# A change to a kernel

A Trainium2 kernel in Tile for eight cores. Each change is traced through the code before it is run; then its result is given, and at the end why.

## The inputs

From the reference program:

~~~python
kernel_name = 'mk_flamingo_gated_d1_seqx_r8_8a0301'
~~~

The reference program's inputs, by name, type and shape, before any split over the cores:

~~~text
x: bfloat16 [128, 64, 128]
ctx_1024: bfloat16 [128, 64, 128]
g_xattn: bfloat16 [1]
g_ffn: bfloat16 [1]
L0_xattn_W_q: bfloat16 [128, 128]
L0_xattn_b_q: bfloat16 [128]
L0_xattn_W_k: bfloat16 [128, 128]
L0_xattn_b_k: bfloat16 [128]
L0_xattn_W_v: bfloat16 [128, 128]
L0_xattn_b_v: bfloat16 [128]
L0_xattn_W_o: bfloat16 [128, 128]
L0_xattn_b_o: bfloat16 [128]
L0_ffn_w_red: bfloat16 [128, 16]
L0_ffn_wg: bfloat16 [8, 16]
L0_ffn_W1: bfloat16 [8, 128, 256]
L0_ffn_b1: bfloat16 [8, 256]
L0_ffn_W2: bfloat16 [8, 256, 128]
L0_ffn_b2: bfloat16 [8, 128]
~~~

## The kernel

This version passes the check below.

~~~python
from concourse import mybir, masks
from concourse.libnrt import PhysicalAddress, get_dma_mask_from_physical, logical_to_physical_core_id
AF = mybir.ActivationFunctionType
OP = mybir.AluOpType
AX = mybir.AxisListType
BF = mybir.dt.bfloat16
FH = mybir.dt.float16
F32 = mybir.dt.float32
I32 = mybir.dt.int32
ET = mybir.EngineType
def input_shard_spec():
    s = (("core_a", "core_b", "hbm"), None, None)
    return {"x": s, "ctx_1024": s}
def kernel(tc, ins, outs):
    nc = tc.nc
    V, S, P, T, SY = nc.vector, nc.scalar, nc.gpsimd, nc.tensor, nc.sync
    out = outs[0]
    A = lambda n: ins["L0_xattn_" + n]
    F = lambda n: ins["L0_ffn_" + n]
    rows = lambda h: h[:, :, :].rearrange("b s d -> (b s) d")
    of = rows(out)
    G8 = [list(range(8))]
    with tc.sbuf_pool(name="sb", bufs=1) as pool, tc.psum_pool(name="ps", bufs=1) as pp:
        n_t = [0]
        def sb(shape, dt, name=None):
            n_t[0] += 1
            return pool.tile(shape, dt, name=name or f"t{n_t[0]}")
        def psS():
            n_t[0] += 1
            return pp.tile([128, 2, 512], F32, name=f"s{n_t[0]}", tag="S", bufs=2)
        def psw(dt=F32):
            n_t[0] += 1
            return pp.tile([128, 512 if dt == F32 else 1024], dt, name=f"w{n_t[0]}", tag="w", bufs=4)
        land = [[sb([128, 4, 128], BF, f"land{c}_{r}") for r in range(8)] for c in range(2)]
        y = [sb([128, 4, 128], BF, f"y{c}") for c in range(2)]
        x_sb = sb([128, 2, 4, 128], BF, "x_sb")
        c_sb = sb([128, 2, 4, 128], BF, "c_sb")
        tok = lambda h, hf: rows(h)[hf * 512:(hf + 1) * 512, :].rearrange("(p t) d -> p t d", t=4)
        Wq, Wk, Wv, Wo = (sb([128, 128], BF, n) for n in ("Wq", "Wk", "Wv", "Wo"))
        W1 = sb([128, 8, 256], BF, "W1")
        W2 = sb([128, 8, 2, 128], BF, "W2")
        b1 = sb([8, 256], BF, "b1")
        b2 = sb([8, 128], BF, "b2")
        wred = sb([128, 16], BF, "wred")
        wg = sb([8, 16], BF, "wg")
        gg = sb([128, 2], BF, "gg")
        cols = sb([128, 3], BF, "cols")
        borow = sb([1, 128], BF, "borow")
        S.preload_act_table_set("natural_log_exp_and_others")
        cv = lambda h: h[:].rearrange("(p o) -> p o", o=1)
        bc1 = lambda h: h[:].rearrange("(a b) -> a b", a=1).to_broadcast([128, 1])
        SY.dma_start(out=x_sb[:, 0], in_=tok(ins["x"], 0))
        S.dma_start(out=c_sb[:, 0], in_=tok(ins["ctx_1024"], 0))
        SY.dma_start(out=Wq[:], in_=A("W_q")[:, :])
        S.dma_start(out=Wk[:], in_=A("W_k")[:, :])
        SY.dma_start(out=cols[:, 0:1], in_=cv(A("b_q")))
        S.dma_start(out=Wv[:], in_=A("W_v")[:, :])
        S.dma_start(out=c_sb[:, 1], in_=tok(ins["ctx_1024"], 1))
        SY.dma_start(out=x_sb[:, 1], in_=tok(ins["x"], 1))
        SY.dma_start(out=gg[:, 0:1], in_=bc1(ins["g_xattn"]))
        SY.dma_start(out=gg[:, 1:2], in_=bc1(ins["g_ffn"]))
        SY.dma_start(out=Wo[:], in_=A("W_o")[:, :])
        SY.dma_start(out=wred[:], in_=F("w_red")[:, :])
        SY.dma_start(out=wg[:], in_=F("wg")[:, :])
        SY.dma_start(out=cols[:, 1:2], in_=cv(A("b_v")))
        SY.dma_start(out=cols[:, 2:3], in_=cv(A("b_o")))
        SY.dma_start(out=borow[:], in_=A("b_o")[:].rearrange("(o p) -> o p", o=1))
        SY.dma_start(out=W1[:], in_=F("W1")[:, :, :].rearrange("e c h -> c e h"))
        SY.dma_start(out=b1[:], in_=F("b1")[:, :])
        SY.dma_start(out=W2[:], in_=F("W2")[:, :, :].rearrange("e (k h) c -> h e k c", k=2))
        SY.dma_start(out=b2[:], in_=F("b2")[:, :])
        R128 = 128 ** 0.5
        E128 = 128e-5
        idb = sb([128, 128], BF, "idb")
        idh = sb([128, 128], FH, "idh")
        idf = sb([128, 128], F32, "idf")
        cenb = sb([128, 128], BF, "cenb")
        cenf = sb([128, 128], F32, "cenf")
        V.memset(idb[:], 0.0)
        masks.make_identity(nc, idb[:], nomemset=True)
        P.tensor_copy(out=idh[:], in_=idb[:])
        P.tensor_copy(out=idf[:], in_=idb[:])
        V.tensor_scalar(out=cenb[:], in0=idb[:], scalar1=-1.0 / 128, scalar2=None, op0=OP.add)
        V.tensor_scalar(out=cenf[:], in0=idb[:], scalar1=-1.0 / 128, scalar2=None, op0=OP.add)
        pi = sb([128, 1], I32, "pi")
        P.iota(pi[:], pattern=[[0, 1]], base=0, channel_multiplier=1)
        V2 = sb([128, 16, 8, 18], FH, "V2")
        P.memset(V2[:], 0.0)
        P.memset(V2[0:64, :, :, 8:9], 1.0)
        P.memset(V2[64:128, :, :, 17:18], 1.0)
        ones = sb([1, 512], FH, "ones")
        V.memset(ones[:], 1.0)
        onec = sb([128, 1], BF, "onec")
        V.memset(onec[:], 1.0)
        epsc = sb([128, 1], F32, "epsc")
        V.memset(epsc[:], E128)
        mhalf = sb([128, 4], F32, "mhalf")
        V.memset(mhalf[:], -0.5)
        oneb = sb([1, 1], BF, "oneb")
        V.memset(oneb[:], 1.0)
        mi = sb([128, 2], I32, "mi")
        V.tensor_scalar(out=mi[:, 0:1], in0=pi[:], scalar1=4, scalar2=1, op0=OP.logical_shift_right, op1=OP.bitwise_and)
        V.tensor_scalar(out=mi[:, 1:2], in0=pi[:], scalar1=3, scalar2=1, op0=OP.logical_shift_right, op1=OP.bitwise_and)
        mf = sb([128, 2], F32, "mf")
        V.tensor_copy(out=mf[:], in_=mi[:])
        qm = sb([128, 2], F32, "qm")
        km = sb([128, 2], F32, "km")
        r8 = 8 ** -0.5
        V.tensor_scalar(out=qm[:, 0:1], in0=mf[:, 0:1], scalar1=-r8, scalar2=r8, op0=OP.mult, op1=OP.add)
        V.tensor_scalar(out=qm[:, 1:2], in0=mf[:, 0:1], scalar1=r8, scalar2=None, op0=OP.mult)
        V.tensor_scalar(out=km[:, 0:1], in0=mf[:, 1:2], scalar1=-1.0, scalar2=1.0, op0=OP.mult, op1=OP.add)
        V.tensor_copy(out=km[:, 1:2], in_=mf[:, 1:2])
        tg = sb([128, 2], F32, "tg")
        qb = sb([128, 2], F32, "qb")
        Wqc = sb([128, 128], FH, "Wqc")
        def prep0():
            w = psw()
            T.matmul(w[:, 0:128], lhsT=cenb[:], rhs=Wq[:], start=True, stop=True)
            V.tensor_scalar(out=Wqc[:], in0=w[:, 0:128], scalar1=R128, scalar2=None, op0=OP.mult)
            V.tensor_scalar(out=qb[:], in0=qm[:], scalar1=cols[:, 0:1], scalar2=None, op0=OP.mult)
        def prep():
            e = sb([128, 2], F32)
            V.tensor_scalar(out=e[:], in0=gg[:], scalar1=40.0, scalar2=None, op0=OP.min)
            S.activation(out=e[:], in_=e[:], func=AF.Exp, scale=2.0)
            V.tensor_scalar(out=e[:], in0=e[:], scalar1=1.0, scalar2=None, op0=OP.add)
            V.reciprocal(out=e[:], in_=e[:])
            V.tensor_scalar(out=tg[:], in0=e[:], scalar1=-2.0, scalar2=1.0, op0=OP.mult, op1=OP.add)
            sq = sb([8, 16], F32)
            ss = sb([8, 1], F32)
            wgn = sb([8, 16], F32)
            V.tensor_tensor(out=sq[:], in0=wg[:], in1=wg[:], op=OP.mult)
            V.tensor_reduce(out=ss[:], in_=sq[:], axis=AX.X, op=OP.add)
            V.tensor_scalar(out=ss[:], in0=ss[:], scalar1=1e-8, scalar2=None, op0=OP.max)
            P.tensor_tensor(out=ss[:], in0=ss[:], in1=mhalf[0:8, 0:1], op=OP.pow)
            V.tensor_scalar(out=wgn[:], in0=wg[:], scalar1=ss[:], scalar2=None, op0=OP.mult)
            w = psw()
            T.matmul(w[0:16, 0:8], lhsT=wgn[:], rhs=idf[0:8, 0:8], start=True, stop=True)
            wgT = sb([16, 8], F32)
            V.tensor_copy(out=wgT[:], in_=w[0:16, 0:8])
            wb = psw(BF)
            T.transpose(out=wb[0:16, 0:128], in_=wred[:], identity=idb[:])
            T.transpose(out=wb[:, 128:256], in_=Wo[:], identity=idb[:])
            wrT = sb([16, 128], F32)
            V.tensor_copy(out=wrT[:], in_=wb[0:16, 0:128])
            WoT = sb([128, 128], BF)
            V.tensor_copy(out=WoT[:], in_=wb[:, 128:256])
            mu = sb([16, 1], F32)
            V.tensor_reduce(out=mu[:], in_=wrT[:], axis=AX.X, op=OP.add)
            V.tensor_scalar(out=mu[:], in0=mu[:], scalar1=1.0 / 128, scalar2=None, op0=OP.mult)
            V.tensor_scalar(out=wrT[:], in0=wrT[:], scalar1=mu[:], scalar2=None, op0=OP.subtract)
            w = psw()
            T.matmul(w[:, 0:8], lhsT=wrT[:], rhs=wgT[:], start=True, stop=True)
            Gf = sb([128, 8], F32)
            Gh = sb([128, 8], BF)
            Gl = sb([128, 8], BF)
            V.tensor_copy(out=Gf[:], in_=w[:, 0:8])
            V.tensor_copy(out=Gh[:], in_=Gf[:])
            V.tensor_tensor(out=Gl[:], in0=Gf[:], in1=Gh[:], op=OP.subtract)
            w = psw()
            T.matmul(w[:, 0:8], lhsT=WoT[:], rhs=Gh[:], start=True, stop=False, skip_group_check=True)
            T.matmul(w[:, 0:8], lhsT=WoT[:], rhs=Gl[:], start=False, stop=True, skip_group_check=True)
            T.matmul(w[:, 8:136], lhsT=WoT[:], rhs=cenb[:], start=False, stop=True, skip_group_check=True)
            WoG = sb([128, 136], FH)
            V.tensor_copy(out=WoG[:], in_=w[:, 0:136])
            w = psw()
            T.matmul(w[:, 0:1], lhsT=Wo[:], rhs=cols[:, 1:2], start=True, stop=True)
            bc = sb([128, 1], F32)
            V.tensor_tensor(out=bc[:], in0=w[:, 0:1], in1=cols[:, 2:3], op=OP.add)
            V.tensor_scalar(out=bc[:], in0=bc[:], scalar1=tg[:, 0:1], scalar2=None, op0=OP.mult)
            w = psw()
            T.matmul(w[0:1, 0:8], lhsT=bc[:], rhs=Gf[:], start=True, stop=True, skip_group_check=True)
            T.matmul(w[0:1, 8:136], lhsT=bc[:], rhs=cenf[:], start=False, stop=True, skip_group_check=True)
            T.matmul(w[0:1, 136:264], lhsT=cols[:, 1:2], rhs=Wo[:], start=False, stop=False, skip_group_check=True)
            T.matmul(w[0:1, 136:264], lhsT=oneb[:], rhs=borow[:], start=False, stop=True, skip_group_check=True)
            bG = sb([1, 4, 8], FH)
            brc = sb([1, 128], FH)
            br = sb([1, 4, 128], FH)
            V.tensor_copy(out=bG[:], in_=w[0:1, 0:8].unsqueeze(1).to_broadcast([1, 4, 8]))
            V.tensor_copy(out=brc[:], in_=w[0:1, 8:136])
            V.tensor_scalar(out=br[:], in0=w[0:1, 136:264].unsqueeze(1).to_broadcast([1, 4, 128]), scalar1=tg[0:1, 0:1], scalar2=None, op0=OP.mult)
            return Gh, Gl, WoG, bG, brc, br
        b1c = sb([128, 2, 8], F32, "b1c")
        corr = sb([8, 128], FH, "corr")
        def prep2():
            wb = psw(BF)
            for c in range(2):
                T.transpose(out=wb[:, c * 8:c * 8 + 8], in_=b1[:, c * 128:(c + 1) * 128], identity=idb[0:8, 0:8])
            V.tensor_copy(out=b1c[:].rearrange("p c e -> p (c e)"), in_=wb[:, 0:16])
        def prep3():
            gb = sb([128, 2, 8], FH)
            S.activation(out=gb[:], in_=b1c[:], func=AF.Gelu)
            gd = sb([128, 2, 64], FH)
            gdv = gd[:].rearrange("p c (e f) -> p c e f", f=8)
            for c in range(2):
                V.tensor_scalar(out=gdv[:, c], in0=gb[:, c].unsqueeze(2).to_broadcast([128, 8, 8]), scalar1=-1.0, scalar2=None, op0=OP.mult)
            V.memset(gd[:, :, 0:64:9], 0.0)
            w = psw()
            T.matmul(w[0:8, 0:128], lhsT=idb[0:8, 0:8], rhs=b2[:], start=True, stop=False)
            for c in range(2):
                for e in range(8):
                    T.matmul(w[0:8, 0:128], lhsT=gdv[:, c, e], rhs=W2[:, e, c], start=False, stop=(c == 1 and e == 7))
            V.tensor_copy(out=corr[:], in_=w[0:8, 0:128])
        xT = sb([128, 2, 512], BF, "xT")
        cT = sb([128, 2, 512], BF, "cT")
        xnT = sb([128, 2, 512], FH, "xnT")
        qe = sb([128, 2, 2, 512], FH, "qe")
        ke = sb([128, 2, 8, 2, 64], FH, "ke")
        rec = sb([128, 4, 32], F32, "rec")
        ctx = sb([128, 4, 2, 128], FH, "ctx")
        aT = sb([128, 2, 4, 8, 16], FH, "aT")
        Pt = [[sb([128, 2, 4, 2, 64], BF, f"P{q}_{r}") for r in range(2)] for q in range(4)]
        def cpy(eng, o, i):
            if eng is S:
                S.copy(out=o, in_=i)
            else:
                eng.tensor_copy(out=o, in_=i)
        def transposes(src, ident, dt, dst, eng, perm=False):
            w = psw(dt)
            for t in range(4):
                T.transpose(out=w[:, t * 128:(t + 1) * 128], in_=src(t), identity=ident[:])
            i_ = w[:, 0:512]
            if perm:
                i_ = i_.rearrange("c (t b q) -> c b t q", t=4, q=16)
                dst = dst.rearrange("c (b t q) -> c b t q", t=4, q=16)
            cpy(eng, dst, i_)
        def front(hf):
            transposes(lambda t: x_sb[:, hf, t], idb, BF, xT[:, hf], S)
            st = sb([128, 4, 6], F32)
            for t in range(4):
                V.bn_stats(out=st[:, t], in_=x_sb[:, hf, t])
            d = sb([128, 4], F32)
            v = sb([128, 4], F32)
            r = sb([128, 4], FH)
            V.tensor_tensor(out=d[:], in0=st[:, :, 1], in1=st[:, :, 4], op=OP.subtract)
            V.tensor_tensor(out=v[:], in0=st[:, :, 2], in1=st[:, :, 5], op=OP.add)
            V.scalar_tensor_tensor(out=d[:], in0=d[:], scalar=32.0, in1=d[:], op0=OP.mult, op1=OP.mult)
            V.tensor_tensor(out=v[:], in0=v[:], in1=d[:], op=OP.add)
            S.activation(out=v[:], in_=v[:], func=AF.Ln, bias=epsc[:])
            S.activation(out=r[:], in_=v[:], func=AF.Exp, scale=-0.5)
            w = psw()
            for t in range(4):
                T.matmul(w[:, t * 128:(t + 1) * 128], lhsT=r[:, t:t + 1].to_broadcast([128, 128]), rhs=idh[:], start=(t == 0), stop=True, skip_group_check=True)
            V.tensor_tensor(out=xnT[:, hf], in0=xT[:, hf], in1=w[:], op=OP.mult)
            transposes(lambda t: c_sb[:, hf, t], idb, BF, cT[:, hf], S, perm=True)
            w = psw()
            T.matmul(w[:], lhsT=Wk[:], rhs=cT[:, hf], start=True, stop=True)
            wk = w[:].rearrange("p (b n) -> p b n", b=8)
            V.tensor_scalar(out=ke[:, hf, :, 0], in0=wk, scalar1=km[:, 0:1], scalar2=None, op0=OP.mult)
            S.activation(out=ke[:, hf, :, 1], in_=wk, func=AF.Copy, scale=km[:, 1:2])
            w = psw()
            T.matmul(w[:], lhsT=Wqc[:], rhs=xnT[:, hf], start=True, stop=True)
            S.activation(out=qe[:, hf, 0], in_=w[:], func=AF.Identity, scale=qm[:, 0:1], bias=qb[:, 0:1])
            V.tensor_scalar(out=qe[:, hf, 1], in0=w[:], scalar1=qm[:, 1:2], scalar2=qb[:, 1:2], op0=OP.mult, op1=OP.add)
        qev = qe[:].rearrange("c f h (t b q) -> c f h t b q", t=4, q=16)
        Wvv = Wv[:].rearrange("c (j e d) -> c e j d", e=2, d=8)
        def vproj(hf):
            w = psw()
            for b in range(8):
                for e in range(2):
                    T.matmul(w[64 * e:64 * e + 64, b * 64:(b + 1) * 64], lhsT=cT[:, hf, b * 64:(b + 1) * 64], rhs=Wvv[:, e], start=(b == 0), stop=True, skip_group_check=True, tile_position=(0, 64 * e))
            wv = w[:].rearrange("p (b j d) -> p b j d", b=8, d=8)
            V.tensor_copy(out=V2[0:64, hf * 8:hf * 8 + 8, :, 0:8], in_=wv[0:64])
            S.copy(out=V2[64:128, hf * 8:hf * 8 + 8, :, 9:17], in_=wv[64:128])
        def scores(qd):
            hf, b0 = qd // 2, (qd % 2) * 4
            for rp in range(2):
                s = psS()
                for i in range(4):
                    b = b0 + i
                    for k in range(2):
                        rg = rp * 2 + k
                        sl = slice(32 * rg, 32 * rg + 32)
                        T.matmul(s[:, k, i * 128:(i + 1) * 128], lhsT=ke[sl, hf, b].rearrange("c e n -> c (e n)"), rhs=qev[sl, hf, :, :, b], start=(i == 0), stop=True, skip_group_check=True, tile_position=(32 * rg, 0))
                S.activation(out=Pt[qd][rp][:].rearrange("p k b h q -> p (k b h q)"), in_=s[:].rearrange("p k n -> p (k n)"), func=AF.Exp)
        def pv(qd):
            hf, b0 = qd // 2, (qd % 2) * 4
            w = psw()
            wv = w[:, 0:288].rearrange("p (a j n) -> p a j n", a=2, n=18)
            for rp in range(2):
                for k in range(2):
                    for hp in range(2):
                        j = (rp * 2 + k) * 2 + hp
                        for i in range(4):
                            po = 64 * (i % 2)
                            T.matmul(wv[po:po + 64, i // 2, j], lhsT=Pt[qd][rp][:, k, i, hp], rhs=V2[:, qd * 4 + i, j], start=(rp + k + hp == 0 and i < 2), stop=True, skip_group_check=True, tile_position=(0, po))
            g = w[:, 0:288].rearrange("p (n d) -> p n d", d=9)
            V.reciprocal(out=rec[:, qd], in_=g[:, :, 8])
            V.scalar_tensor_tensor(out=ctx[:, qd].rearrange("p a (n d) -> p (a n) d", d=8), in0=g[:, :, 0:8], scalar=tg[:, 0:1], in1=rec[:, qd].unsqueeze(2).to_broadcast([128, 32, 8]), op0=OP.mult, op1=OP.mult)
            w = psw(FH)
            for a in range(2):
                T.transpose(out=w[:, a * 128:(a + 1) * 128], in_=ctx[:, qd, a], identity=idh[:])
            V.tensor_copy(out=aT[:, hf, :, b0:b0 + 4], in_=w[:, 0:256].rearrange("c (b t q) -> c t b q", t=4, q=16))
        x1 = sb([128, 2, 4, 128], F32, "x1")
        xcT = sb([128, 2, 512], FH, "xcT")
        sqT = sb([128, 2, 512], BF, "sqT")
        sc = sb([128, 2, 4], F32, "sc")
        cat = sb([128, 2, 4, 16], FH, "cat")
        catT = sb([16, 2, 512], FH, "catT")
        mb = sb([128, 2, 8, 512], FH, "mb")
        def oproj(hf, W):
            Gh, Gl, WoG, bG, brc, br = W
            aF = aT[:, hf].rearrange("c t b q -> c (t b q)")
            w = psw()
            T.matmul(w[:], lhsT=cenb[:], rhs=xT[:, hf], start=True, stop=False)
            T.matmul(w[:], lhsT=brc[:], rhs=ones[:], start=False, stop=False)
            T.matmul(w[:], lhsT=WoG[:, 8:136], rhs=aF, start=False, stop=True)
            S.activation(out=sqT[:, hf], in_=w[:], func=AF.Square)
            V.tensor_scalar(out=xcT[:, hf], in0=w[:], scalar1=R128, scalar2=None, op0=OP.mult)
            l = psw()
            T.matmul(l[:, 0:32], lhsT=ones[:, 0:128], rhs=bG[:].rearrange("p t d -> p (t d)"), start=True, stop=False, skip_group_check=True)
            for t in range(4):
                lx = xT[:, hf, t * 128:(t + 1) * 128]
                T.matmul(l[:, t * 8:t * 8 + 8], lhsT=lx, rhs=Gh[:], start=False, stop=False, skip_group_check=True)
                T.matmul(l[:, t * 8:t * 8 + 8], lhsT=lx, rhs=Gl[:], start=False, stop=False, skip_group_check=True)
            for t in range(4):
                T.matmul(l[:, t * 8:t * 8 + 8], lhsT=aF[:, t * 128:(t + 1) * 128], rhs=WoG[:, 0:8], start=False, stop=True, skip_group_check=True)
            for t in range(4):
                T.matmul(l[:, 32 + t:33 + t], lhsT=sqT[:, hf, t * 128:(t + 1) * 128], rhs=onec[:], start=False, stop=True, skip_group_check=True)
            L = l[:, 0:32].rearrange("p (t e) -> p t e", e=8)
            mx = sb([128, 4], F32)
            r = sb([128, 4], F32)
            V.tensor_reduce(out=mx[:], in_=L, axis=AX.X, op=OP.max)
            mxb = mx[:].unsqueeze(2).to_broadcast([128, 4, 8])
            V.tensor_tensor(out=cat[:, hf, :, 0:8], in0=L, in1=mxb, op=OP.is_ge)
            if hf == 0:
                S.activation(out=r[:], in_=l[:, 32:36], func=AF.Ln, bias=epsc[:])
                S.activation(out=r[:], in_=r[:], func=AF.Exp, scale=-0.5)
            else:
                V.tensor_scalar(out=r[:], in0=l[:, 32:36], scalar1=E128, scalar2=None, op0=OP.add)
                P.tensor_tensor(out=r[:], in0=r[:], in1=mhalf[:], op=OP.pow)
            rb = r[:].unsqueeze(2).to_broadcast([128, 4, 8])
            V.tensor_tensor(out=cat[:, hf, :, 8:16], in0=cat[:, hf, :, 0:8], in1=rb, op=OP.mult)
            wo = psw(FH)
            for t in range(4):
                T.transpose(out=wo[0:16, t * 128:(t + 1) * 128], in_=cat[:, hf, t], identity=idh[:])
            V.tensor_copy(out=catT[:, hf], in_=wo[0:16, 0:512])
            for e in range(8):
                [SY, P][e % 2].dma_start(out=mb[:, hf, e], in_=catT[8 + e:9 + e, hf].unsqueeze(1).to_broadcast([1, 128, 512]))
            w = psw()
            T.matmul(w[:], lhsT=idb[:], rhs=x_sb[:, hf].rearrange("p t d -> p (t d)"), start=True, stop=False, skip_group_check=True)
            T.matmul(w[:], lhsT=ones[:, 0:128], rhs=br[:].rearrange("p t d -> p (t d)"), start=False, stop=False, skip_group_check=True)
            for t in range(4):
                T.matmul(w[:, t * 128:(t + 1) * 128], lhsT=aF[:, t * 128:(t + 1) * 128], rhs=Wo[:], start=False, stop=True, skip_group_check=True)
            V.tensor_copy(out=x1[:, hf].rearrange("p t d -> p (t d)"), in_=w[:])
            dl = sb([128, 4, 8], F32)
            V.tensor_tensor(out=dl[:], in0=L, in1=mxb, op=OP.subtract)
            V.tensor_tensor(out=dl[:], in0=dl[:], in1=rb, op=OP.mult)
            z = sb([128, 4], F32)
            if hf == 0:
                S.activation(out=dl[:], in_=dl[:], func=AF.Exp, scale=R128)
            else:
                th = sb([128, 4, 8], F32)
                S.activation(out=th[:], in_=dl[:], func=AF.Tanh, scale=0.5 * R128)
                V.tensor_scalar(out=dl[:], in0=th[:], scalar1=-1.0, scalar2=1.0, op0=OP.mult, op1=OP.add)
                V.reciprocal(out=dl[:], in_=dl[:])
                V.scalar_tensor_tensor(out=dl[:], in0=th[:], scalar=1.0, in1=dl[:], op0=OP.add, op1=OP.mult)
            V.tensor_reduce(out=z[:], in_=dl[:], axis=AX.X, op=OP.add)
            V.reciprocal(out=z[:], in_=z[:])
            V.tensor_scalar(out=sc[:, hf], in0=z[:], scalar1=tg[:, 1:2], scalar2=None, op0=OP.mult)
        xm = sb([128, 2, 8, 512], FH, "xm")
        gt = sb([128, 2, 8, 2, 512], FH, "gt")
        def moe(hf):
            o = psw()
            for e in range(8):
                h = psS()
                V.tensor_tensor(out=xm[:, hf, e], in0=xcT[:, hf], in1=mb[:, hf, e], op=OP.mult)
                for c in range(2):
                    T.matmul(h[:, c], lhsT=W1[:, e, c * 128:(c + 1) * 128], rhs=xm[:, hf, e], start=True, stop=True)
                    S.activation(out=gt[:, hf, e, c], in_=h[:, c], func=AF.Gelu, bias=b1c[:, c, e:e + 1])
                for c in range(2):
                    for t in range(4):
                        T.matmul(o[:, t * 128:(t + 1) * 128], lhsT=gt[:, hf, e, c, t * 128:(t + 1) * 128], rhs=W2[:, e, c], start=(e + c + t == 0), stop=False, skip_group_check=True)
            for t in range(4):
                T.matmul(o[:, t * 128:(t + 1) * 128], lhsT=catT[0:8, hf, t * 128:(t + 1) * 128], rhs=corr[:], start=False, stop=True, skip_group_check=True)
            for t in range(4):
                V.scalar_tensor_tensor(out=y[hf][:, t], in0=o[:, t * 128:(t + 1) * 128], scalar=sc[:, hf, t:t + 1], in1=x1[:, hf, t], op0=OP.mult, op1=OP.add)
        prep0()
        front(0)
        vproj(0)
        scores(0)
        scores(1)
        front(1)
        W = prep()
        pv(0)
        pv(1)
        vproj(1)
        for qd in (2, 3):
            scores(qd)
        prep2()
        oproj(0, W)
        for qd in (2, 3):
            pv(qd)
        oproj(1, W)
        prep3()
        with tc.collective(replica_groups=G8, shared_outs=[land[c][r][:] for c in range(2) for r in range(1, 8)], sems=14) as cc:
            for hf in range(2):
                moe(hf)
                for arm in tc.SwitchCoreId([ET.Pool, ET.SP]):
                    r = arm.logical % 8
                    if r:
                        dst = logical_to_physical_core_id(arm.logical - r)
                        pa = PhysicalAddress.from_phys(dst, node_id=arm.node_id_4)
                        mask = get_dma_mask_from_physical(arm.pa.phys, dst)
                        cc.remote_dma(land[hf][r][:], y[hf][:], remote_sem=cc.sems[hf * 7 + r - 1], pid=pa.pnc, routing_id=pa.rid, dma_engine_mask=mask)
                    else:
                        ot = lambda q: of[q * 1024 + hf * 512:q * 1024 + (hf + 1) * 512, :].rearrange("(p t) d -> p t d", t=4)
                        SY.dma_start(out=ot(0), in_=y[hf][:])
                        if hf == 0:
                            cc.wait_entry_barrier(synchronizes=[land[c][q][:] for c in range(2) for q in range(1, 8)])
                        for q in range(1, 8):
                            m = get_dma_mask_from_physical(logical_to_physical_core_id(arm.logical + q), arm.pa.phys)
                            cc.wait_inc(cc.sems[hf * 7 + q - 1], bin(m).count("1"), acquire=[land[hf][q][:]])
                            SY.dma_start(out=ot(q), in_=land[hf][q][:])
~~~

## The check

Each version is built for the chip and then run in the instruction-level simulator with its race detector on. The run must end, and the outputs must be finite and agree with the reference within bounds. A version can fail by a data race, a semaphore race, a deadlock, NaN or inf, wrong values, a read of memory that it has not written, or a refusal by the build. The simulator fills memory that was never written with NaN and refuses most reads of bytes that still belong to an earlier tile. Tile gives a tile its slot at its first write; tiles of one tag take their slots in the order in which the code first writes them, while other ready work may be reordered; a deadlock over slots is found when the kernel is built.

## Change 1, to the kernel above

~~~diff
--- before.py
+++ after.py
@@ -37,16 +37,16 @@
         c_sb = sb([128, 2, 4, 128], BF, "c_sb")
         tok = lambda h, hf: rows(h)[hf * 512:(hf + 1) * 512, :].rearrange("(p t) d -> p t d", t=4)
         Wq, Wk, Wv, Wo = (sb([128, 128], BF, n) for n in ("Wq", "Wk", "Wv", "Wo"))
-        W1 = sb([128, 8, 256], BF, "W1")
+        W1 = sb([128, 8, 256], FH, "W1")
+        W1a = sb([128, 8, 256], BF, "W1a")
+        W1r = sb([128, 8, 256], BF, "W1r")
         W2 = sb([128, 8, 2, 128], BF, "W2")
-        b1 = sb([8, 256], BF, "b1")
         b2 = sb([8, 128], BF, "b2")
         wred = sb([128, 16], BF, "wred")
         wg = sb([8, 16], BF, "wg")
         gg = sb([128, 2], BF, "gg")
         cols = sb([128, 3], BF, "cols")
         borow = sb([1, 128], BF, "borow")
-        S.preload_act_table_set("natural_log_exp_and_others")
         cv = lambda h: h[:].rearrange("(p o) -> p o", o=1)
         bc1 = lambda h: h[:].rearrange("(a b) -> a b", a=1).to_broadcast([128, 1])
         SY.dma_start(out=x_sb[:, 0], in_=tok(ins["x"], 0))
@@ -56,6 +56,7 @@
         SY.dma_start(out=cols[:, 0:1], in_=cv(A("b_q")))
         S.dma_start(out=Wv[:], in_=A("W_v")[:, :])
         S.dma_start(out=c_sb[:, 1], in_=tok(ins["ctx_1024"], 1))
+        S.preload_act_table_set("natural_log_exp_and_others")
         SY.dma_start(out=x_sb[:, 1], in_=tok(ins["x"], 1))
         SY.dma_start(out=gg[:, 0:1], in_=bc1(ins["g_xattn"]))
         SY.dma_start(out=gg[:, 1:2], in_=bc1(ins["g_ffn"]))
@@ -65,8 +66,10 @@
         SY.dma_start(out=cols[:, 1:2], in_=cv(A("b_v")))
         SY.dma_start(out=cols[:, 2:3], in_=cv(A("b_o")))
         SY.dma_start(out=borow[:], in_=A("b_o")[:].rearrange("(o p) -> o p", o=1))
-        SY.dma_start(out=W1[:], in_=F("W1")[:, :, :].rearrange("e c h -> c e h"))
-        SY.dma_start(out=b1[:], in_=F("b1")[:, :])
+        P.memset(W1r[96:128].rearrange("p e h -> p (e h)").bitcast(F32), 0.0)
+        SY.dma_start(out=W1a[0:127], in_=F("W1")[:, 0:127, :].rearrange("e c h -> c e h"))
+        SY.dma_start(out=W1a[127:128], in_=F("b1")[:, :].unsqueeze(0))
+        SY.dma_start(out=W1r[0:127], in_=F("W1")[:, 127:128, :].rearrange("e c h -> c e h").to_broadcast([127, 8, 256]))
         SY.dma_start(out=W2[:], in_=F("W2")[:, :, :].rearrange("e (k h) c -> h e k c", k=2))
         SY.dma_start(out=b2[:], in_=F("b2")[:, :])
         R128 = 128 ** 0.5
@@ -85,7 +88,7 @@
         pi = sb([128, 1], I32, "pi")
         P.iota(pi[:], pattern=[[0, 1]], base=0, channel_multiplier=1)
         V2 = sb([128, 16, 8, 18], FH, "V2")
-        P.memset(V2[:], 0.0)
+        P.memset(V2[:].rearrange("p a b c -> p (a b c)").bitcast(F32), 0.0)
         P.memset(V2[0:64, :, :, 8:9], 1.0)
         P.memset(V2[64:128, :, :, 17:18], 1.0)
         ones = sb([1, 512], FH, "ones")
@@ -179,27 +182,9 @@
             V.tensor_copy(out=brc[:], in_=w[0:1, 8:136])
             V.tensor_scalar(out=br[:], in0=w[0:1, 136:264].unsqueeze(1).to_broadcast([1, 4, 128]), scalar1=tg[0:1, 0:1], scalar2=None, op0=OP.mult)
             return Gh, Gl, WoG, bG, brc, br
-        b1c = sb([128, 2, 8], F32, "b1c")
-        corr = sb([8, 128], FH, "corr")
         def prep2():
-            wb = psw(BF)
-            for c in range(2):
-                T.transpose(out=wb[:, c * 8:c * 8 + 8], in_=b1[:, c * 128:(c + 1) * 128], identity=idb[0:8, 0:8])
-            V.tensor_copy(out=b1c[:].rearrange("p c e -> p (c e)"), in_=wb[:, 0:16])
-        def prep3():
-            gb = sb([128, 2, 8], FH)
-            S.activation(out=gb[:], in_=b1c[:], func=AF.Gelu)
-            gd = sb([128, 2, 64], FH)
-            gdv = gd[:].rearrange("p c (e f) -> p c e f", f=8)
-            for c in range(2):
-                V.tensor_scalar(out=gdv[:, c], in0=gb[:, c].unsqueeze(2).to_broadcast([128, 8, 8]), scalar1=-1.0, scalar2=None, op0=OP.mult)
-            V.memset(gd[:, :, 0:64:9], 0.0)
-            w = psw()
-            T.matmul(w[0:8, 0:128], lhsT=idb[0:8, 0:8], rhs=b2[:], start=True, stop=False)
-            for c in range(2):
-                for e in range(8):
-                    T.matmul(w[0:8, 0:128], lhsT=gdv[:, c, e], rhs=W2[:, e, c], start=False, stop=(c == 1 and e == 7))
-            V.tensor_copy(out=corr[:], in_=w[0:8, 0:128])
+            for e in range(8):
+                P.tensor_tensor(out=W1[:, e], in0=W1a[:, e], in1=W1r[:, e], op=OP.subtract)
         xT = sb([128, 2, 512], BF, "xT")
         cT = sb([128, 2, 512], BF, "cT")
         xnT = sb([128, 2, 512], FH, "xnT")
@@ -292,6 +277,7 @@
             V.tensor_copy(out=aT[:, hf, :, b0:b0 + 4], in_=w[:, 0:256].rearrange("c (b t q) -> c t b q", t=4, q=16))
         x1 = sb([128, 2, 4, 128], F32, "x1")
         xcT = sb([128, 2, 512], FH, "xcT")
+        V.memset(xcT[96:128], 1.0)
         sqT = sb([128, 2, 512], BF, "sqT")
         sc = sb([128, 2, 4], F32, "sc")
         cat = sb([128, 2, 4, 16], FH, "cat")
@@ -305,7 +291,7 @@
             T.matmul(w[:], lhsT=brc[:], rhs=ones[:], start=False, stop=False)
             T.matmul(w[:], lhsT=WoG[:, 8:136], rhs=aF, start=False, stop=True)
             S.activation(out=sqT[:, hf], in_=w[:], func=AF.Square)
-            V.tensor_scalar(out=xcT[:, hf], in0=w[:], scalar1=R128, scalar2=None, op0=OP.mult)
+            V.tensor_scalar(out=xcT[0:127, hf], in0=w[0:127], scalar1=R128, scalar2=None, op0=OP.mult)
             l = psw()
             T.matmul(l[:, 0:32], lhsT=ones[:, 0:128], rhs=bG[:].rearrange("p t d -> p (t d)"), start=True, stop=False, skip_group_check=True)
             for t in range(4):
@@ -335,7 +321,9 @@
                 T.transpose(out=wo[0:16, t * 128:(t + 1) * 128], in_=cat[:, hf, t], identity=idh[:])
             V.tensor_copy(out=catT[:, hf], in_=wo[0:16, 0:512])
             for e in range(8):
-                [SY, P][e % 2].dma_start(out=mb[:, hf, e], in_=catT[8 + e:9 + e, hf].unsqueeze(1).to_broadcast([1, 128, 512]))
+                [SY, P][e % 2].dma_start(out=mb[0:127, hf, e], in_=catT[8 + e:9 + e, hf].unsqueeze(1).to_broadcast([1, 127, 512]))
+                if e == 0:
+                    SY.dma_start(out=mb[127:128, hf], in_=catT[0:8, hf].unsqueeze(0))
             w = psw()
             T.matmul(w[:], lhsT=idb[:], rhs=x_sb[:, hf].rearrange("p t d -> p (t d)"), start=True, stop=False, skip_group_check=True)
             T.matmul(w[:], lhsT=ones[:, 0:128], rhs=br[:].rearrange("p t d -> p (t d)"), start=False, stop=False, skip_group_check=True)
@@ -361,17 +349,21 @@
         gt = sb([128, 2, 8, 2, 512], FH, "gt")
         def moe(hf):
             o = psw()
+            def down(e):
+                for c in range(2):
+                    for t in range(4):
+                        T.matmul(o[:, t * 128:(t + 1) * 128], lhsT=gt[:, hf, e, c, t * 128:(t + 1) * 128], rhs=W2[:, e, c], start=(e + c + t == 0), stop=False, skip_group_check=True)
             for e in range(8):
                 h = psS()
                 V.tensor_tensor(out=xm[:, hf, e], in0=xcT[:, hf], in1=mb[:, hf, e], op=OP.mult)
                 for c in range(2):
                     T.matmul(h[:, c], lhsT=W1[:, e, c * 128:(c + 1) * 128], rhs=xm[:, hf, e], start=True, stop=True)
-                    S.activation(out=gt[:, hf, e, c], in_=h[:, c], func=AF.Gelu, bias=b1c[:, c, e:e + 1])
-                for c in range(2):
-                    for t in range(4):
-                        T.matmul(o[:, t * 128:(t + 1) * 128], lhsT=gt[:, hf, e, c, t * 128:(t + 1) * 128], rhs=W2[:, e, c], start=(e + c + t == 0), stop=False, skip_group_check=True)
-            for t in range(4):
-                T.matmul(o[:, t * 128:(t + 1) * 128], lhsT=catT[0:8, hf, t * 128:(t + 1) * 128], rhs=corr[:], start=False, stop=True, skip_group_check=True)
+                S.activation(out=gt[:, hf, e], in_=h[:], func=AF.Gelu)
+                if e:
+                    down(e - 1)
+            down(7)
+            for t in range(4):
+                T.matmul(o[:, t * 128:(t + 1) * 128], lhsT=catT[0:8, hf, t * 128:(t + 1) * 128], rhs=b2[:], start=False, stop=True, skip_group_check=True)
             for t in range(4):
                 V.scalar_tensor_tensor(out=y[hf][:, t], in0=o[:, t * 128:(t + 1) * 128], scalar=sc[:, hf, t:t + 1], in1=x1[:, hf, t], op0=OP.mult, op1=OP.add)
         prep0()
@@ -391,7 +383,6 @@
         for qd in (2, 3):
             pv(qd)
         oproj(1, W)
-        prep3()
         with tc.collective(replica_groups=G8, shared_outs=[land[c][r][:] for c in range(2) for r in range(1, 8)], sems=14) as cc:
             for hf in range(2):
                 moe(hf)
~~~

### Trace

1. Hunks in the diff's order.
   - `W1` becomes fp16; `W1a` and `W1r`, bf16 `[128, 8, 256]`, are new; `b1` goes.
   - The activation table preload moves behind the first DMA issues.
   - `W1r[96:128]` is memset. DMAs fill `W1a[0:127]`, `W1a[127:128]` and `W1r[0:127]`.
   - The `V2` memset goes through an F32 bitcast.
   - `b1c`, `corr` and `prep3` go; `prep2` becomes eight Pool subtractions into `W1`.
   - `xcT[96:128]` is memset to 1.0, and `oproj` writes rows 0:127 only.
   - `mb[0:127]` gets the scaled masks; `mb[127:128, hf]` gets the plain masks by one DMA from `catT[0:8, hf]`.
   - `moe` has one Gelu over both halves of `h` (tag S), `down` delayed by one expert (tag w), and `b2` as final operand.

2. Algebra of the weights. Does dropping channel 127 keep the product? `xcT` is the centred vector, so its channels sum to zero and channel 127 is minus the sum of the others. Hence the sum of `W1[c]*xc[c]` equals the sum over c below 127 of `(W1[c]-W1[127])*xc[c]`. The code forms exactly `W1a - W1r`. `cenb` holds 127/128 and -1/128, both exact in bf16. `WoG` and `brc` are fp16, so the sum is zero up to small rounding. The identity holds within that rounding.

3. Row 127. `W1r[127]` is zero from the memset and `W1a[127]` is `b1`, so `W1[127, e] = b1[e]`. The moving value is `xcT[127] * mb[127, hf, e] = 1 * mask`. For a selected expert the bias is added once; otherwise every row of `xm` is 0 and Gelu(0) is 0. The old `corr` subtracted the Gelu of the bias for unselected experts. That term is now zero, leaving mask times `b2`, which the final four matmuls add. Values agree.

4. Who writes each new byte before its read?
   - `W1r`: memset covers 96..127, the broadcast DMA covers 0..126. Rows 96..126 are written twice; Tile tracks that write-after-write on one tile, so the DMA waits for Pool. Row 127 stays zero.
   - `W1a`: 0..126 and 127, disjoint, complete.
   - `W1`: e = 0, 3, 7 each cover all 128 partitions and 256 columns. The first use is in `moe(0)`.
   - `xcT`: the memset covers both halves at 96..127, then `oproj` replaces 96..126. The write to `xcT[0:127, hf]` is later in code than the memset, so rows 96..126 end with its values; it does not cover row 127, which keeps 1.0.
   - `mb`: rows 0..126 for each e come from eight DMAs. Row 127 for all e comes from the extra DMA, issued at e == 0. The multiply in `moe` reads all rows and depends on both.

5. Shapes and dtypes. `W1r[96:128]` has 2048 bf16, or 1024 F32. `V2` has 16*8*18 = 2304 fp16, or 1152 F32; zero bits are the same in either dtype. `F("W1")[:, 127:128, :]` rearranged is `[1, 8, 256]`, broadcast in DRAM to 127 rows. `b1` unsqueezed is `[1, 8, 256]`, also DRAM. Pool's subtraction has only SBUF operands. The down product already mixes an fp16 stationary operand with bf16 `W2`, and `catT` with `b2` is the same pair of dtypes at contraction 8 and 8.

6. DMA limits. With 127 partitions the Trainium skill's DMA page gives k = 1 on HWDGE. `W1a[0:127]` has 127*8 = 1016 runs, plus one for the semaphore, far under 65,535. Slow, but it completes.

7. Does the new SBUF source address the right bytes? `catT[0:8, hf].unsqueeze(0)` has shape `[1, 8, 512]`, so the partition step lies in dim 1 behind a dim of size 1. The Trainium skill's DMA page warns that a non-leading dim which steps whole partitions builds but mis-addresses on the chip, because the partition comes from dim 0. Read literally, mask 1 would come from bytes past `catT`'s row in partition 0. If the builder drops the size-1 dim, the source is `[8, 512]` with partitions leading and the destination is `[1, 4096]` bytes contiguous in partition 127: 8*512 elements on each side. A flat reading by the simulator also gives the intended rows. The printed lines do not show which lowering is used, so this place stays partly open.

8. PSUM in `moe`. `h` is two banks, bufs 2. Trip e = 0: slot 0, two matmuls with `start=True` in separate banks, then one Gelu over 1024 columns. The Gelu reads both banks after both matmuls. e = 1: slot 1, its Gelu, then `down(0)`. e = 2: slot 0 again after Gelu 0. e = 7: slot 1, then `down(6)` and `down(7)`. `down` reads `gt`, not `h`, so a slot is freed by its Gelu alone and no cycle forms.

9. Accumulation in `o`. Its first write moves to `down(0)`; `e + c + t == 0` holds only there, so one `first_mm` clears the bank and the t = 1..3 columns overwrite cleared bits. Nothing else of tag w is first written between `psw()` and `down(0)`. The closing matmuls have `start=False`. The order of `first_mm` stands.

10. Engine neighbours. Removed `prep2` and `prep3` each drop one w tile with its evacuation; all later w tiles simply take slots earlier. The moved preload still precedes every activation in code order. Gelu without a bias tile takes the default, as the Exp in `scores` does. Remote DMA, semaphores and `land` are untouched. `xcT[0:127]` read from `w[0:127]` starts at partition 0, while the memsets start at 96 with 32 partitions, so both fit.

11. Weighing. The algebra, the coverage of row 127, the PSUM order and the slots all close. The riskiest new access is the DMA into `mb[127:128, hf]`. Its destination is contiguous, and the line `in_=catT[0:8, hf].unsqueeze(0)` names the right eight rows if the leading size-1 dim is dropped or flattened. Should it be taken literally, a read past the row or wrong masks would come first. The forecast leans to a pass, with that doubt kept.

Verdict before the run: it passes the check (chance of passing: 66 in 100).

### Result

The version was refused by the build.

~~~text
ValueError: I-611: neuron-cc cannot compile the DMA traced at kernel.py:352. Its source access pattern on catT_222 is [[1, 1], [1024, 8], [1, 512]] ([step, count] in elements, after Bass reshaped it to match the other side), starting at element 0. Dim 0 has a step of 1, but dim 0 on SB visits partitions, which are 1024 elements apart in this tensor. To stay inside one partition, make that partition dim 0 with a count of 1 and put the steps in later dims, for example tile[p : p + 1, :].rearrange("o (a b) -> o a b", b=...). To visit several partitions, step a multiple of 1024 elements, or issue one DMA for each step of dim 0.
~~~

## Trying a fix

Step 7 found this fault. `[[1, 1], [1024, 8], [1, 512]]` is `catT[0:8, hf].unsqueeze(0)`: the size-1 dim stayed in front, and the 1024-element partition step sits in dim 1. Each DMA must read one partition in dim 0, or step whole rows of `catT` there; the destination already lies inside partition 127, so regrouping it cannot help.

~~~diff
--- before.py
+++ after.py
@@ -323,6 +323,5 @@
             for e in range(8):
                 [SY, P][e % 2].dma_start(out=mb[0:127, hf, e], in_=catT[8 + e:9 + e, hf].unsqueeze(1).to_broadcast([1, 127, 512]))
-                if e == 0:
-                    SY.dma_start(out=mb[127:128, hf], in_=catT[0:8, hf].unsqueeze(0))
+                SY.dma_start(out=mb[127:128, hf, e], in_=catT[e:e + 1, hf])
             w = psw()
             T.matmul(w[:], lhsT=idb[:], rhs=x_sb[:, hf].rearrange("p t d -> p (t d)"), start=True, stop=False, skip_group_check=True)
~~~

Both sides now have the shape `[1, 512]`, one partition in dim 0 and a contiguous run, so no later dim steps partitions. Eight DMAs per half fill every plain mask of row 127, and each multiply in `moe` depends on its own one. The other new DMAs with an unsqueezed or broadcast source read DRAM. The remaining risk is a second fault behind the refusal, such as the error bound under the differenced weights. A pass is likely. Chance of passing: 85 in 100.

The patched version passed the check.

The run confirms that the patched version builds and passes; it was not run on a chip, and no hunk was tested alone. The patch cures the fault and gives up only the single gather: one DMA per half becomes eight. Reading one partition in dim 0, as the patch does, is one way and no general rule, for the message allows several, by whole rows in dim 0. "read DRAM" is false for the new `mb[0:127, hf, e]` copies, whose broadcast source is `catT` in SBUF.

## Why change 1 failed

The partition of an SBUF operand comes from dim 0 of its access pattern alone; the refusal states this, and so does the Trainium skill's DMA page. Before the change, each mask DMA sliced one row, `catT[8 + e:9 + e, hf]`, and put its extra dim behind the partition dim with `unsqueeze(1)`. Dim 0 therefore stayed the partition dim, and the broadcast dim stepped nothing.

On a chip. The build refuses this version, so no program exists and nothing reaches a chip.

The trace in hindsight. Step 7 went wrong in its weighing. It found the line and cited the right rule, then let it go: "If the builder drops the size-1 dim, the source is `[8, 512]`". Nothing printed supports that. The destination `mb[127:128, hf]` has the same leading dim of 1, so both sides already match as three dims. The steps could be written out from `catT = sb([16, 2, 512], FH, "catT")` before any run.

The step also called the 4096 destination elements "bytes"; they are fp16, 8192 bytes. Step 11 carried the same assumption into the forecast of a pass.

Steps 5 and 9 hold in what they say of the `catT` with `b2` matmul and of tag w in `moe`.

To carry over. Where a change adds or reshapes a DMA, write out each SBUF side as [step, count] pairs and check that dim 0 has a count of 1 or steps whole rows of the tile, and that the later dims stay inside one partition; an `unsqueeze(0)` on a multi-partition slice moves the partition step into dim 1.
